# A change to a kernel

A Trainium2 kernel in raw Bass. Each change is traced through the code before it is run; then its result is given, and at the end why.

## The inputs

From the reference program:

~~~python
kernel_name = 'mk_macaron_d2_jaxref_r8_9b4be4'
~~~

The reference program's inputs, by name, type and shape:

~~~text
L0_attn_x: float32 [1, 2048, 128]
L0_attn_log_A: float32 [128, 64]
L0_attn_B_param: float32 [128, 64]
L0_attn_C_param: float32 [128, 64]
L0_attn_D_param: float32 [128]
L0_attn_log_dt: float32 [128]
L0_attn_ln_gamma: float32 [128]
L0_attn_ln_beta: float32 [128]
L0_attn_W_out: float32 [128, 128]
L0_attn_b_out: float32 [128]
L0_ffn_wqkv: float32 [2, 128, 1536]
L0_ffn_q_scale: float32 [2, 64]
L0_ffn_k_scale: float32 [2, 64]
L0_ffn_wo: float32 [2, 512, 128]
L0_ffn_ln_g: float32 [2, 128]
L0_ffn_ln_b: float32 [2, 128]
L0_ffn_w1: float32 [2, 128, 682]
L0_ffn_b1: float32 [2, 682]
L0_ffn_w2: float32 [2, 341, 128]
L0_ffn_b2: float32 [2, 128]
L1_attn_u_w: float32 [256, 128]
L1_attn_u_b: float32 [256]
L1_attn_v_w: float32 [256, 128]
L1_attn_v_b: float32 [256]
L1_attn_o_w: float32 [128, 256]
L1_attn_o_b: float32 [128]
L1_attn_t_zero: float32 [8, 1]
L1_attn_t_pos: float32 [8, 255]
L1_ffn_w_router: float32 [128, 8]
L1_ffn_w1: float32 [8, 128, 512]
L1_ffn_b1: float32 [8, 512]
L1_ffn_w2: float32 [8, 512, 128]
L1_ffn_b2: float32 [8, 128]
~~~

## The kernel

This version passes the check below. Parts that the changes do not touch are left out, as marked.

~~~python
from contextlib import ExitStack
import numpy as np
import concourse.bass as bass
from concourse import mybir
F32 = mybir.dt.float32
BF16 = mybir.dt.bfloat16
U32 = mybir.dt.uint32
I32 = mybir.dt.int32
ALU = mybir.AluOpType
ACT = mybir.ActivationFunctionType
AX = mybir.AxisListType
P = 128
T = 2048
DM = 128
C = 512
NCH = T // C
# ... lines 17 to 20 left out
HID = int(DM * 4 * 2 / 3)
# ... lines 22 to 25 left out
NE, MH = 8, 512
MB = MH // P
VW = DH + 1
NT = 2 * T // P + NE - 1
ROW = DM + 1
REGION = T
SLOTS = NE * REGION + (NT + 1) * P
# ... lines 33 to 38 left out
def shape_constants():
# ... lines 40 to 60 left out
    centre = ident - 1.0 / DM
    mean = np.full((P, P), 1.0 / DM)
# ... lines 63 to 67 left out
    expert = np.tile(np.arange(NE)[None, :], (P, 1))
    earlier = (i[:, None] < i[None, :]) * 1.0
# ... lines 70 to 73 left out
    cols = [ident, centre, mean, heads, flip, taps, decays, expert, back,
# ... lines 75 to 79 left out
WA_COLS = 3 * INNER + HP * DM + NPRM_A
WM_COLS = 2 * HID + 3 * DM + NPRM_M
SSM_COLS = 3 * NS + 5 + 3 * DM + DM
KTB, KTN = 9, 4
KT_PIECES = L // KTN
PICK_STEPS, RANK_STEPS, MAP_STEPS = 5, 8, 22
UO_BANK = (3, 0, 6, 1)
STEPS = HP * 2 * NCH
ROUNDS = STEPS + 2 * HP
def macaron_kernel(nc, ins, out, stages="FSFMUM"):
    with ExitStack() as ctx:
        arena = ctx.enter_context(nc.sbuf_tensor("arena", [P, 53200], F32))
        top = [0]
        def cols(n):
            a = arena[:, top[0]:top[0] + n]
            top[0] += n
            return a
        def sem(name):
            return ctx.enter_context(nc.semaphore(name))
        X = cols(T)
        YA, YB = cols(T + 4), cols(T + 4)
        H2 = cols(T)
        rot0 = top[0]
# ... lines 103 to 108 stand in the diff
        SSMP = cols(SSM_COLS + DM + DM // 2)
        work = top[0]
        ident, centre, mean, heads_sum, flip = [CST[:, k * P:(k + 1) * P] for k in range(5)]
        o = 5 * P
        taps, decays, expert_id = CST[:, o:o + L], CST[:, o + L:o + 2 * L], CST[:, o + 2 * L:o + 2 * L + NE]
        o += 2 * L + NE
        back, eps_c, tiny_c, unshift_c, zero_c, floor_c = [CST[:, o + k:o + k + 1] for k in range(6)]
        o += 6
        earlier, ones = CST[:, o:o + P], CST[:, o + P:o + 2 * P]
# ... lines 118 to 124 left out
        w_o = [w[:, 3 * INNER:3 * INNER + HP * DM].rearrange("p (h n) -> p h n", h=HP) for w in WA]
        prm_a = [w[:, WA_COLS - NPRM_A:WA_COLS] for w in WA]
        w1 = [w[:, 0:2 * HID] for w in WM]
        w2 = [w[:, 2 * HID:2 * HID + 3 * DM].rearrange("p (k n) -> p k n", k=3) for w in WM]
# ... lines 129 to 131 left out
        for n in (NS, NS, NS, 1, 1, 1, 1, 1, DM, DM, DM, DM, DM, DM // 2):
# ... lines 133 to 162 left out
        assert o + 3 * C <= 2 * NE * MH
        a_c, cb, edt, a_t, cb_t = log_a, prm_b, log_dt, log_a_t, prm_b_t
        DD = DM // 2
        flat = lambda a: a.rearrange("p a b -> p (a b)")
        KC = HC[:, 0:2 * L - 1]
        KT = arena[:, work + C:work + 3 * C].rearrange("p (b t n) -> p b t n", b=4, t=KTN)
        WOUT = ta.rearrange("p (j n) -> p j n", j=4)
        E = [a.rearrange("p (d n) -> p d n", n=NS) for a in (YA[:, 0:T], arena[:, work + 13 * C:work + 17 * C])]
        UH = [a.rearrange("p (d c) -> p d c", c=NL) for a in (TA.rearrange("p b k n -> p (b k n)"), OT.rearrange("p h n -> p (h n)"))]
        A64 = YM[:, 0:T].rearrange("p (d c) -> p d c", c=NL)
        YS = YA[:, 0:T].rearrange("p (i a) -> p i a", a=DM // 4)
# ... lines 174 to 180 stand in the diff
        RSTD = cols(T // P)
        PRE = cols((T // P + 1) * NE).rearrange("p (t e) -> p t e", e=NE)
        OH = cols(T // P * 2 * NE).rearrange("p (t k e) -> p t k e", k=2, e=NE)
        TOPI = cols(T // P * NE).bitcast(U32).rearrange("p (t e) -> p t e", e=NE)
        RSUM = cols(T // P)
        SLOTF = by_tile(2)
        SLOT = cols(T // P * 2).bitcast(U32).rearrange("p (t k) -> p t k", k=2)
        CNT, HAVE, LAST, FIRST, ROW0, FILL = [cols(NE) for _ in range(6)]
        OVER = cols(NE * T // P).rearrange("p (e t) -> p e t", e=NE)
        MAPA, MAPB = [cols(NT * NE).rearrange("p (s e) -> p s e", e=NE) for _ in range(2)]
# ... lines 191 to 199 left out
        B1E = cols(4 * MB).rearrange("p (b n) -> p b n", b=4)
        YO = cols(4 * DM).rearrange("p (b n) -> p b n", b=4)
        DST = cols(4).bitcast(U32)
        YC = cols(2 * T).rearrange("p (k t n) -> p k t n", k=2, n=DM)
        UV = cols(8 * C).rearrange("p (b k n) -> p b k n", b=2, k=4)
        WU = cols(2 * 256 + 2 * DM + 7)
# ... lines 206 to 210 left out
        MW1, MW2 = R[:, 0:NE * MH], R[:, NE * MH:2 * NE * MH]
        ZEROS = YM[:, 4:4 + SLOTS * ROW // P // CLEARS]
        banks = ctx.enter_context(nc.psum_tensor("banks", [P, 8 * C], F32))
        bank = [banks[:, i * C:(i + 1) * C] for i in range(8)]
        bank01 = banks[:, 0:2 * C]
        a_dram = nc.dram_tensor("ssm_a", [DM, NS], F32, kind="Internal")
# ... lines 217 to 219 left out
        outs_dram = nc.dram_tensor("moe_outs", [2 * T + NT * P, DM], F32, kind="Internal")
# ... lines 221 to 225 left out
        v_carry, v_shift, moe_w_in, moe_s_in, unit_in, x_out = [sem(n) for n in (
            "v_carry", "v_shift", "moe_w_in", "moe_s_in", "unit_in", "x_out")]
        table_dve, table_act, kt_prod, kt_weighed, kt_sum, kt_exp, kt_done, gt_prod, gt_exp, gt_done = [sem(n) for n in (
            "table_dve", "table_act", "kt_prod", "kt_weighed", "kt_sum", "kt_exp", "kt_done", "gt_prod", "gt_exp", "gt_done")]
        x_base = sem("x_base")
        mask_done, pool_init, x_ffn, x_ssm, x_unit = [sem(n) for n in (
            "mask_done", "pool_init", "x_ffn", "x_ssm", "x_unit")]
# ... lines 233 to 238 left out
        wrc, router_mm, pick_dve, rank_mm, rank_dve, xtok_mm, tok_dve, tok_act, xtok_done = [sem(n) for n in (
            "wrc", "router_mm", "pick_dve", "rank_mm", "rank_dve", "xtok_mm", "tok_dve", "tok_act", "xtok_done")]
# ... lines 241 to 251 left out
        proj, cos_done, sin_done, rot_sum, halo, sq_done, ss_mm, ss_log, ss_rstd, unit_done = [sem(n) for n in (
            "proj", "cos_done", "sin_done", "rot_sum", "halo", "sq_done", "ss_mm", "ss_log", "ss_rstd", "unit_done")]
# ... lines 254 to 267 left out
        for kind in stages:
            plan.append((kind, norms, seen[kind]))
            norms += {"F": 1, "S": 0, "M": 1, "U": 0}[kind] * NCH
            seen[kind] += 1
        def uses(b, run, t):
            return run * len(range(b, NT, 4)) + len(range(b, t, 4))
        def decay_piece(q):
            return slice(L * (1 - q % 2), L * (2 - q % 2)), DD * (q % 2) + 16 * (q // 2)
# ... lines 276 to 282 stand in the diff
        def ssm_norm(c, p):
            return SN_ORDER.index((c, p)) + 1
        def x_whole(eng, k):
            if k == 0:
                for c in range(NCH):
                    eng.wait_ge(x_in[c], 16)
                return
            kind, _, run = plan[k - 1]
            if kind == "F":
                eng.wait_ge(x_ffn, NCH * (run + 1))
            elif kind == "S":
                eng.wait_ge(x_ssm, NCH)
            elif kind == "M":
# ... lines 296 to 333 left out
        def _(sp):
            for c in range(NCH):
                sp.dma_start(X[:, c * C:(c + 1) * C], ins["x"][:, c * C:(c + 1) * C]).then_inc(x_in[c], 16)
            sp.wait_ge(x_in[1], 16)
            sp.dma_start(ROT[:, :, 0:C], ins["rot"][:, :, 0:C]).then_inc(rot_in[0], 16)
            sp.dma_start(OT[:, 0:3].rearrange("p h n -> p (h n)"), ins["mask"]).then_inc(mask_in, 16)
            sp.dma_start(ROT[:, :, C:2 * C], ins["rot"][:, :, C:2 * C]).then_inc(rot_in[1], 16)
            sp.dma_start(WM[0], ins["wm"][0]).then_inc(wm_in[0], 16)
            sp.dma_start(SSMP[:, 0:SSM_COLS], ins["ssm"][:, 0:SSM_COLS]).then_inc(ssm_in, 16)
            for c in range(2, NCH):
# ... lines 344 to 349 stand in the diff
                    sp.dma_start(flat(E[k])[L * h:L * (h + 1)], rows.partition_broadcast(L)).then_inc(e_in[k], 16)
            def load_toeplitz():
                for h in range(2):
                    sp.dma_start(TG[L * h:L * (h + 1), DD * h:DD * (h + 1), :],
                                 bass.AP(kernel_dram.ap().tensor, DD * h * (2 * L - 1), [[1, L], [2 * L - 1, DD], [1, L]])
                                 ).then_inc(toeplitz_in, 16)
            def load_wout():
                for q in range(4):
                    for j in range(4):
                        d0 = DD * (j // 2) + j % 2
                        sp.dma_start(WOUT[32 * q:32 * (q + 1), j], ins["ssm"][d0:d0 + DD - 1:2, SSM_COLS:SSM_COLS + DM]).then_inc(wout_in, 16)
            def load_experts():
                sp.dma_start(MW1, ins["mw1"]).then_inc(moe_w_in, 16)
                sp.dma_start(MW2, ins["mw2"]).then_inc(moe_w_in, 16)
            for k, (kind, norm0, run) in enumerate(plan):
# ... lines 365 to 393 left out
                    sp.wait_ge(unit_done, STEPS)
                    sp.wait_ge(pt_mm, 2 * STEPS)
                    load_decays(1)
                    sp.wait_ge(kernel_out, 16)
                    sp.wait_ge(o_mm, 2 * STEPS)
                    sp.wait_ge(hm_done, 3 * (2 * NCH - 1))
                    load_toeplitz()
                if kind == "M":
# ... lines 402 to 408 stand in the diff
                        sp.wait_ge(hm_done, 3 * (4 * NCH - 1))
                        load_experts()
                    sp.wait_ge(rows_out, 2 * T // P * 16 * (run + 1))
                    sp.wait_ge(map_dve, MAP_STEPS * (run + 1))
                    for t in range(NT):
                        g = run * NT + t
                        row = sp.value_load(TILE_ROWI[0:1, t:t + 1], min_val=0, max_val=SLOTS - P)
                        if t >= 4:
# ... lines 417 to 419 left out
                    if run == 0:
                        sp.dma_start(WU, ins["unit"]).then_inc(unit_in, 16)
# ... lines 422 to 431 left out
        def _(pe):
            mm = nc.tensor.matmul
            give_credit(pe, [ln_cen, ln_var])
            def ssm_centred(c, p):
# ... lines 436 to 441 left out
                mm(bank[SN_CEN[c]], centre, (X, YB)[p][:, c * C:(c + 1) * C], start=True, stop=True).then_inc(sn_cen, 1)
            def ssm_variance(c, p):
# ... lines 444 to 446 left out
                mm(bank[SN_VAR], mean, sq[:, (i - 1) % 2], start=True, stop=True).then_inc(sn_var, 1)
            def ssm_transpose(c):
                pe.wait_ge(sn_out, ssm_norm(c, 1))
                for k in range(8):
                    at = c * C + k * L
                    for h in range(2):
                        rows = slice(DD * h, DD * (h + 1))
                        last = mm(bank[SN_CEN[c]][rows, k * DD:(k + 1) * DD], H2[rows, at:at + L], ident[rows, rows], start=True, stop=True)
                last.then_inc(u_mm, 1)
            def first_centred(n0, c, run):
# ... lines 457 to 459 left out
                    pe.wait_ge(x_in[c], 16)
                mm(bank[LN_CEN[c]][:], centre, X[:, c * C:(c + 1) * C], start=True, stop=True).then_inc(ln_cen, 1)
            def first_variance(n0, c):
                need(pe, ln_sq, n0 + c + 1)
                mm(bank[LN_VAR[c]][:], mean, MSQ if c else sq[:, 0], start=True, stop=True).then_inc(ln_var, 1)
            def centred(src, c, to=None):
                mm(bank[c if to is None else to][:], centre, src[:, c * C:(c + 1) * C], start=True, stop=True).then_inc(ln_cen, 1)
            def variance(n0, c, to=None):
# ... lines 468 to 477 stand in the diff
                last.then_inc(router_mm, 1)
            def token_rows(moe, c):
                for t in range(TILES):
                    at = c * C + t * P
                    last = mm(bank[MX_TOK[moe][c]][:, t * P:(t + 1) * P], X[:, at:at + P], centre, start=True, stop=True)
                last.then_inc(xtok_mm, 1)
            def rank(moe, c):
                pe.wait_ge(pick_dve, PICK_STEPS * (NCH * moe + c + 1))
                mine = MINE[:, c * TILES:(c + 1) * TILES].rearrange("p t e -> p (t e)")
                n = TILES * NE
                to = bank[MX_RANK[moe][c]]
                mm(to[:, n:2 * n], earlier, mine, start=True, stop=True)
                mm(to[:, 2 * n:3 * n], ones, mine, start=True, stop=True).then_inc(rank_mm, 1)
            def ffn(norm0, run):
                def project(s, n):
# ... lines 493 to 501 left out
                    for k in range(2):
                        w0 = k * INNER + hp * P
                        mm(bank[k], w_qkv[d][:, w0:w0 + P], src, start=True, stop=True).then_inc(proj, 1)
                def transpose_out(s, n, at, to=7):
                    pe.wait_ge(o_norm, 2 * n + 2)
                    if to == 7:
                        bank7_read(pe, run, at)
                    for t in range(TILES):
                        last = nc.tensor.transpose(bank[to][:, t * P:(t + 1) * P], ON[:, n % 2, t], ident)
                    last.then_inc(ot_mm, 1)
                def masks(s, n):
# ... lines 513 to 518 stand in the diff
                            h = slice(e * DH, (e + 1) * DH)
                            mm(bank[3 + e][r * WIN:(r + 1) * WIN, :], IDENTB[h, h], MASK[h, kind * C:(kind + 1) * C],
                               start=True, stop=False, skip_group_check=True)
                def scores(s, n):
                    hp = s % HP
                    pe.wait_ge(unit_done, n + 1)
                    for w in range(2 * TILES):
                        r0, c0 = WIN * (w % 2), P * (w // 2)
                        for e in range(2):
                            p0 = e * DH
                            keys = KP[p0:p0 + DH, hp, w * WIN:w * WIN + P].rearrange("p (b n) -> p b n", b=2)
                            last = mm(bank[3 + e][r0:r0 + WIN, c0:c0 + P].rearrange("p (b n) -> p b n", b=2),
# ... lines 531 to 533 left out
                def values(s, n, e):
# ... lines 535 to 541 left out
                    if True:
                        pe.wait_ge(pt_evac, 2 * n + e + 1)
                        for w in range(2 * TILES):
                            t, r0 = w // 2, WIN * (w % 2)
                            last = mm(bank[5 + e][r0:r0 + WIN, t * VW:(t + 1) * VW], PRT[:, e, w * WIN:(w + 1) * WIN],
                                      (VS if w % 2 == 0 else V)[:, t, 2 * hp + e, :], start=True, stop=True)
                        last.then_inc(o_mm, 1)
                def square_sum(s, n):
                    pe.wait_ge(sq_done, n + 1)
                    bank2_read(pe, run, s)
                    for j in range(4):
                        last = mm(bank[2][32 * j:32 * j + 32, 0:256], heads_sum[:, 48:80], SQ[:, 256 * j:256 * j + 256],
                                  start=True, stop=True)
                    last.then_inc(ss_mm, 1)
                def project_v(g, s):
                    d, c, gg = g // NCH, g % NCH, 2 * NCH * run + g
                    for t in range(TILES):
                        if t == 0:
                            pe.wait_ge(ss_log, STEPS * run + s + 1)
                        elif t == 1:
# ... lines 562 to 568 left out
                        mm(bank[(2, 7)[t % 2]][:], (YA, YM)[d][:, x0:x0 + P], w_qkv[d][:, 2 * INNER:],
# ... lines 570 to 576 left out
                def output(g, s):
                    d, gg = g // NCH, 2 * NCH * run + g
                    pe.wait_ge(ot_evac, HP * (gg + 1))
                    for hp in range(HP):
                        last = mm(bank[7 if s < STEPS else 0][:], w_o[d][:, hp], OT[:, hp], start=(hp == 0), stop=(hp == HP - 1))
                    last.then_inc(wo_mm, 1)
                def mlp_norm(g, s):
# ... lines 584 to 586 left out
                    mm(bank[7][:], centre, YB[:, c * C:(c + 1) * C], start=True, stop=True).then_inc(mn_cen, 1)
# ... lines 588 to 593 left out
                    mm(bank[2][:], mean, MSQ, start=True, stop=True).then_inc(mn_var, 1)
# ... lines 595 to 600 left out
                def last_centred():
                    gg = 2 * NCH * (run + 1) - 1
                    pe.wait_ge(yb_ready, gg + 1)
                    mm(bank[5][:], centre, YB[:, (NCH - 1) * C:NCH * C], start=True, stop=True).then_inc(mn_cen, 1)
                def last_variance():
                    gg = 2 * NCH * (run + 1) - 1
                    pe.wait_ge(mn_sq, gg + 1)
                    mm(bank[6][:], mean, MSQ, start=True, stop=True).then_inc(mn_var, 1)
                def hidden(g, s, j):
# ... lines 610 to 620 left out
                    mm(bank[2][0:m, :], w1[d][:, HID + k0:HID + k0 + m], HN, start=True, stop=True).then_inc(g_mm, 1)
# ... lines 622 to 625 left out
                    mm(bank[7][0:m, :], w1[d][:, k0:k0 + m], HN, start=True, stop=True).then_inc(a_mm, 1)
                def last_hidden(j):
# ... lines 628 to 632 left out
                    elif j == 1:
# ... lines 634 to 636 left out
                    mm(bank[gb][0:m, :], w1[1][:, HID + k0:HID + k0 + m], HN, start=True, stop=True).then_inc(g_mm, 1)
                    if j == 2:
                        pe.wait_ge(hm_done, 3 * gg + 1)
                    mm(bank[ab][0:m, :], w1[1][:, k0:k0 + m], HN, start=True, stop=True).then_inc(a_mm, 1)
                def mlp_output(g, s):
# ... lines 642 to 645 left out
                    else:
                        after(pe, mlp_out, gg)
                    for j, (k0, m) in enumerate(HBLK):
                        last = mm(bank[2][:], w2[d][0:m, j], HM[0:m, j], start=(j == 0), stop=(j == 2))
                    last.then_inc(w2_mm, 1)
                for s in range(STEPS + 1):
                    n, hp, g = STEPS * run + s, s % HP, s // HP
                    if s < STEPS:
                        project(s, n)
# ... lines 655 to 661 stand in the diff
                        first_centred(norm0, 1, run)
                    if s >= 4:
                        transpose_out(s - 4, n - 4, s)
                    filled = g >= 2 and hp in (1, 3) or hp == 2 and s >= 6
                    if s >= 3:
                        values(s - 3, n - 3, 0)
                    if filled:
                        values(s - 3, n - 3, 1)
                    if s < STEPS:
# ... lines 671 to 678 left out
                    elif s in (4, 5):
                        first_norm(s - 2, s)
                    elif s >= 3 and not filled:
# ... lines 682 to 689 left out
                    if hp == 3 and g >= 1:
                        output(g - 1, s)
                    if s >= 2:
                        transpose_scores(s - 2, n - 2)
                s, n = STEPS + 1, STEPS * (run + 1)
                if run:
                    route(0, 0)
                transpose_out(29, n - 3, s)
                masks(31, n - 1)
# ... lines 699 to 706 stand in the diff
                if run:
                    pe.wait_ge(xtok_done, 1)
                transpose_out(30, n - 2, s, 0)
                for e in range(2):
                    values(31, n - 1, e)
                if run:
                    pe.wait_ge(x_ffn, NCH + 2)
                    token_rows(0, 1)
                    route(0, 1)
                else:
                    ssm_centred(0, 0)
# ... lines 718 to 731 stand in the diff
                last_hidden(1)
                if not run:
                    ssm_variance(1, 0)
                last_hidden(2)
                if run:
                    pe.wait_ge(xtok_done, 3)
                    pe.wait_ge(rank_dve, 2 * RANK_STEPS)
                    pe.wait_ge(x_ffn, NCH + 3)
# ... lines 740 to 744 left out
            def ssm():
# ... lines 746 to 766 left out
                for dd in range(DD):
                    for h in range(2):
                        frm, to = slice(L * h, L * (h + 1)), slice(L * (1 - h), L * (2 - h))
                        at = dd % 16 * NL
                        last = mm(bank[4 + dd // 16][to, at + 1:at + NL], E[dd // (DD // 2)][frm, dd % (DD // 2), :],
# ... lines 772 to 776 left out
                for k in range(DM // 4):
                    if k % 8 == 0:
                        pe.wait_ge(state_scan, 2 + k // 4)
                    for j in range(4):
                        h, dd = j // 2, 2 * k + j % 2
                        last = mm(bank[k // 8][32 * j:32 * (j + 1), k % 8 * L:(k % 8 + 1) * L], UH[h][:, dd, :], TG[:, DD * h + dd, :],
# ... lines 783 to 787 left out
                for i in range(16):
                    for q in range(4):
                        last = mm(bank[4 + i // 4][32 * q:32 * (q + 1), i % 4 * P:(i % 4 + 1) * P],
# ... lines 791 to 794 left out
                for z in range(2):
                    pe.wait_ge(yt_evac, z + 1)
                    pe.wait_ge(yt_evac_dve, z + 1)
                    for j in range(4):
                        for q in range(4):
                            rows = slice(32 * q, 32 * (q + 1))
                            last = mm(bank[q][:, 256 * z:256 * (z + 1)], WOUT[rows, j], YT[rows, 8 * z:8 * z + 8, 32 * j:32 * (j + 1)],
                                      start=(j == 0), stop=(j == 3))
                    last.then_inc(wout_mm, 1)
            def mixture(norm0, moe):
                if moe == 0:
                    rank(0, 2)
# ... lines 807 to 809 left out
                    rank(0, 3)
                pe.wait_ge(moe_w_in, 32)
                pe.wait_ge(map_dve, MAP_STEPS * (moe + 1))
                def take(t, g):
# ... lines 814 to 816 left out
                    nc.tensor.transpose(bank[t % 2][:, 0:P], XG[:, t % 4, 0:DM], ident).then_inc(xt_mm, 1)
                def hidden(t, g):
# ... lines 819 to 822 left out
                    for j in range(MB):
                        last = mm(bank[2 + t % 2][:, j * P:(j + 1) * P], W1E[:, t % 2, j * P:(j + 1) * P], XT[:, t % 2],
                                  start=True, stop=True)
                    last.then_inc(h_mm, 1)
                def expert_out(t, g):
                    at = pe.value_load(TILE_EI[0:1, t:t + 1], min_val=0, max_val=NE - 1)
# ... lines 829 to 831 left out
                    for j in range(MB):
                        last = mm(bank[4 + t % 2][:, 0:DM], GT[:, t % 2, j * P:(j + 1) * P], MW2[:, bass.ds(at * MH + j * DM, DM)],
                                  start=(j == 0), stop=(j == MB - 1))
# ... lines 835 to 850 left out
            def combine(moe, c, to):
                pe.wait_ge(outs_in[c], 32 * (moe + 1))
                pe.wait_ge(diag_done, 2 * (NCH * moe + c + 1))
                for t in range(TILES):
                    for k in range(2):
                        last = mm(bank[to][:, t * P:(t + 1) * P], YC[:, k, c * TILES + t], DIAG[k][:, c * TILES + t],
                                  start=(k == 0), stop=(k == 1))
                last.then_inc(acc_mm, 1)
            def unit(mix):
# ... lines 860 to 863 left out
                def unit_centred(c):
                    pe.wait_ge(x_moe, c + 1)
                    mm(bank[4 + c % 2][:], centre, X[:, c * C:(c + 1) * C], start=True, stop=True).then_inc(sn_cen, 1)
                def unit_variance(c):
# ... lines 868 to 870 left out
                    mm(bank[6][:], mean, HC, start=True, stop=True).then_inc(sn_var, 1)
                def up(c, parts=range(4)):
# ... lines 873 to 875 left out
                    for k in parts:
# ... lines 877 to 881 left out
                        mm(bank[q % 3][:], WU[:, k * P:(k + 1) * P], H2[:, c * C:(c + 1) * C], start=True, stop=True).then_inc(uv_mm, 1)
                def down(c):
                    pe.wait_ge(gated, 2 * c + 2)
                    if c == 2:
                        pe.wait_ge(sn_log, SN0 + 2 * NCH)
                    for k in range(2):
                        last = mm(bank[UO_BANK[c]][:], WU[:, 4 * P + k * P:4 * P + (k + 1) * P], UV[:, c % 2, k],
                                  start=(k == 0), stop=(k == 1))
# ... lines 890 to 902 stand in the diff
                unit_variance(0)
                mixed(1)
                unit_centred(1)
                unit_variance(1)
# ... lines 907 to 935 stand in the diff
                elif kind == "S":
                    ssm()
                elif kind == "U":
                    unit(norm0)
                elif kind == "M":
                    mixture(norm0, run)
        @block.scalar
        def _(act):
# ... lines 944 to 1005 left out
            def tokens(moe, c):
                k = NCH * moe + c
                tt = slice(c * TILES, (c + 1) * TILES)
                act.wait_ge(tok_dve, 2 * k + 2)
                A(RSTD[:, tt], MOMENT[:, tt, 1], ACT.Ln, bias=eps_c).then_inc(tok_act, 1)
                act.wait_ge(tok_act, 2 * k + 1)
                A(RSTD[:, tt], RSTD[:, tt], ACT.Exp, scale=-0.5, bias=zero_c).then_inc(tok_act, 1)
                act.wait_ge(tok_act, 2 * k + 2)
                act.wait_ge(xtok_mm, k + 1)
                if moe and c == 0:
                    act.wait_ge(rows_out, 2 * T // P * 16 * moe)
                for t in range(TILES):
                    at = c * TILES + t
                    last = A(XTOK[:, 0, at, 0:DM], bank[MX_TOK[moe][c]][:, t * P:(t + 1) * P], ACT.Copy, scale=RSTD[:, at:at + 1])
                last.then_inc(xtok_done, 1)
                act.wait_ge(xtok_done, 2 * k + 1)
                A(XTOK[:, 1, tt, 0:DM], XTOK[:, 0, tt, 0:DM], ACT.Copy).then_inc(xtok_done, 1)
# ... lines 1023 to 1025 left out
            def ffn(norm0, run):
# ... lines 1027 to 1031 left out
                def copy_out(s, n):
                    d = s // (HP * NCH)
                    after(act, swap_in, 64 * n)
                    after(act, cos_done, n)
# ... lines 1036 to 1117 left out
                if run:
                    tokens(0, 0)
# ... lines 1120 to 1132 left out
                if run:
                    tokens(0, 1)
# ... lines 1135 to 1140 left out
                if run:
                    tokens(0, 2)
# ... lines 1143 to 1188 left out
            def mixture(norm0, moe):
                if moe == 0:
                    tokens(0, 3)
# ... lines 1192 to 1197 left out
                def gelu(t, g):
# ... lines 1199 to 1202 left out
                    for j in range(MB):
# ... lines 1204 to 1212 left out
            def unit(mix):
# ... lines 1214 to 1246 left out
                unit_logs(0)
                unit_square(1)
                unit_scale(0)
                unit_logs(1)
                unit_scale(1)
                silu(0)
                unit_square(2)
                silu(1)
# ... lines 1255 to 1265 stand in the diff
                tokens(1, 2)
                tokens(1, 3)
            act.dma_start(CST, ins["cst"]).then_inc(cst_in, 16)
            act.dma_start(WA[0], ins["wa"][0]).then_inc(wa_in[0], 16)
            log_exp_table()
            act.wait_ge(cst_in, 16)
            for k, (kind, norm0, run) in enumerate(plan):
                if kind == "F":
# ... lines 1274 to 1276 left out
                elif kind == "S":
                    ssm()
                elif kind == "M":
                    mixture(norm0, run)
                    log_exp_table()
                elif kind == "U":
                    unit(norm0)
        @block.vector
        def _(dve):
# ... lines 1286 to 1338 left out
                for p0, p1, shift in halves:
                    last = TT(YA[p0:p1, c * C + shift:(c + 1) * C + shift], bank[LN_CEN[c]][p0:p1, :], by[p0:p1], ALU.mult)
                last.then_inc(ln_out, 1)
            n = [0]
            def chained(instruction, s):
                instruction.then_inc(s, 1)
                n[0] += 1
                dve.wait_ge(s, n[0])
# ... lines 1347 to 1354 stand in the diff
                tt = slice(c * TILES, (c + 1) * TILES)
                if c == 0:
                    nc.vector.tensor_scalar(PRE[:, 0], expert_id, float(REGION), None, ALU.mult)
                dve.wait_ge(router_mm, k + 1)
                for t in range(TILES):
                    last = nc.vector.max(TOPL[:, c * TILES + t], part(moe, c, 0)[:, t])
                chained(last, pick_dve)
                for t in range(TILES):
                    at = c * TILES + t
                    last = nc.vector.max_index(TOPI[:, at], TOPL[:, at], part(moe, c, 0)[:, t])
                chained(last, pick_dve)
                chained(nc.vector.tensor_copy(IDXF[:, tt], TOPI[:, tt]), pick_dve)
                each = expert_id.unsqueeze(1).unsqueeze(1).to_broadcast([P, TILES, 2, NE])
                chained(TT(OH[:, tt], each, IDXF[:, tt, 0:2].unsqueeze(3).to_broadcast([P, TILES, 2, NE]), ALU.is_equal), pick_dve)
                chained(TT(MINE[:, tt], OH[:, tt, 0], OH[:, tt, 1], ALU.add), pick_dve)
                assert n[0] == PICK_STEPS * (k + 1)
            def moments(moe, c):
                k = NCH * moe + c
                dve.wait_ge(xtok_mm, k + 1)
                for t in range(TILES):
                    last = nc.vector.bn_stats(PART[:, c * TILES + t], bank[MX_TOK[moe][c]][:, t * P:(t + 1) * P])
                last.then_inc(tok_dve, 1)
                dve.wait_ge(tok_dve, 2 * k + 1)
                for t in range(TILES):
                    last = nc.vector.bn_aggr(MOMENT[:, c * TILES + t], PART[:, c * TILES + t])
                last.then_inc(tok_dve, 1)
            def gates_start(moe):
                dve.wait_ge(tok_act, 2 * NCH * (moe + 1))
                TT(GATE, TOPL, TOPL[:, :, 0:1].to_broadcast([P, T // P, NE]), ALU.subtract).then_inc(gate_step, 1)
                dve.wait_ge(gate_step, 6 * moe + 1)
                TT(GATE, GATE, wide(RSTD, NE), ALU.mult).then_inc(gate_step, 1)
# ... lines 1386 to 1392 left out
            def rank(moe, c):
                k = NCH * moe + c
                n[0] = RANK_STEPS * k
                tt = slice(c * TILES, (c + 1) * TILES)
                if moe and c == 0:
                    dve.wait_ge(rows_out, 2 * T // P * 16 * moe)
                nc.vector.tensor_copy(XTOK[:, :, tt, DM:DM + 1], pair_ids[:, :, tt].unsqueeze(3))
                dve.wait_ge(rank_mm, k + 1)
                for t in range(TILES):
                    at = c * TILES + t
                    chained(TT(PRE[:, at + 1], part(moe, c, 2)[:, t], PRE[:, at], ALU.add), rank_dve)
                chained(TT(PB[:, tt], part(moe, c, 1), PRE[:, tt], ALU.add), rank_dve)
                chained(TT(OH[:, tt], OH[:, tt], PB[:, tt].unsqueeze(2).to_broadcast([P, TILES, 2, NE]), ALU.mult), rank_dve)
                chained(nc.vector.tensor_reduce(SLOTF[:, tt], OH[:, tt], AX.X, ALU.add), rank_dve)
                chained(nc.vector.tensor_copy(SLOT[:, tt], SLOTF[:, tt]), rank_dve)
                assert n[0] == RANK_STEPS * (k + 1)
            def ffn(norm0, run):
# ... lines 1410 to 1435 left out
                def divide(n):
                    o = [bank[5 + e][:, 0:TILES * VW].rearrange("p (t n) -> p t n", n=VW) for e in range(2)]
                    after(dve, ot_mm, n - 1)
                    for e in range(2):
                        dve.wait_ge(o_mm, 2 * n + e + 1)
                        nc.vector.reciprocal(rec[:, e].unsqueeze(2), o[e][:, :, DH:VW]).then_inc(o_rec, 1)
                    for e in range(2):
                        dve.wait_ge(o_rec, 2 * n + e + 1)
                        TT(ON[:, n % 2, :, e * DH:(e + 1) * DH], o[e][:, :, 0:DH], wide(rec[:, e], DH), ALU.mult).then_inc(o_norm, 1)
# ... lines 1445 to 1490 left out
                for s in range(STEPS + 1):
# ... lines 1492 to 1505 left out
                    if s >= 3:
                        divide(n - 3)
# ... lines 1508 to 1516 left out
                        mlp_residual(g - 2, gg - 2)
                    if hp == 3 and g >= 1:
                        residual(g - 1, gg - 1)
                    if n == 7:
                        small_tables()
                    if 0 <= n - KTB - 3 < KT_PIECES:
                        tap_sum(n - KTB - 3)
                    if n == KTB + 3 + KT_PIECES:
# ... lines 1525 to 1539 stand in the diff
                    rank(0, 0)
                residual(7, gg - 1)
                if run:
                    pick(0, 1)
                gate(6, gg - 2, 1)
                if run:
                    moments(0, 1)
                gate(6, gg - 2, 2)
                mlp_norm(7, gg - 1)
                if run:
                    rank(0, 1)
# ... lines 1551 to 1556 left out
                if run:
                    pick(0, 2)
                    moments(0, 2)
# ... lines 1560 to 1607 left out
            def mixture(norm0, moe):
                def tile_map():
                    n[0] = MAP_STEPS * moe
                    chained(STT(out=CNT, in0=expert_id, scalar=-float(REGION), in1=PRE[:, T // P], op0=ALU.mult, op1=ALU.add), map_dve)
                    chained(TT(OVER, wide(CNT, T // P), across(counts, NE), ALU.is_gt), map_dve)
                    chained(nc.vector.tensor_reduce(HAVE, OVER, AX.X, ALU.add), map_dve)
                    chained(nc.vector.tensor_tensor_scan(LAST, ones[:, 0:NE], HAVE, 0.0, ALU.mult, ALU.add), map_dve)
# ... lines 1615 to 1617 left out
                    chained(TT(MAPA, wide(slot_ids, NE), across(LAST, NT), ALU.is_ge), map_dve)
                    chained(nc.vector.tensor_reduce(TILE_E, MAPA, AX.X, ALU.add), map_dve)
                    chained(nc.vector.tensor_scalar(TILE_E, TILE_E, float(NE - 1), None, ALU.min), map_dve)
                    chained(TT(MAPA, wide(TILE_E, NE), across(expert_id, NT), ALU.is_equal), map_dve)
# ... lines 1622 to 1628 left out
                    chained(nc.vector.tensor_scalar(SPARE, slot_ids, float(P), spare_row, ALU.mult, ALU.add), map_dve)
                    chained(STT(out=SPARE, in0=VALID, scalar=0.0, in1=SPARE, op0=ALU.is_equal, op1=ALU.mult), map_dve)
                    assert n[0] == MAP_STEPS * (moe + 1), n[0]
                if moe == 0:
                    rank(0, 2)
                    pick(0, 3)
                    moments(0, 3)
                    rank(0, 3)
                tile_map()
# ... lines 1638 to 1643 stand in the diff
                    if t >= 2:
                        dve.wait_ge(h_mm, g - 1)
                    if t >= 4:
                        dve.wait_ge(h_gelu, 4 * (g - 3))
                    nc.vector.tensor_copy(W1E[:, t % 2], MW1[:, bass.ds(expert[t] * MH, MH)])
                    nc.vector.tensor_copy(B1E[:, t % 4], MB1[:, bass.ds(expert[t] * MB, MB)]).then_inc(w1_done, 1)
                def out_bias(t, g):
                    dve.wait_ge(o2_mm, g + 1)
                    if t >= 4:
                        dve.wait_ge(outs_out[t % 4], uses(t % 4, moe, t) * 16)
                    TT(YO[:, t % 4], bank[4 + t % 2][:, 0:DM], MB2[:, bass.ds(expert[t] * DM, DM)], ALU.add).then_inc(y_done, 1)
                def destination(t, g):
# ... lines 1656 to 1658 left out
                    STT(out=DST[:, t % 4:t % 4 + 1], in0=XG[:, t % 4, DM:DM + 1], scalar=VALID[:, t:t + 1],
# ... lines 1660 to 1677 left out
            def unit(mix):
# ... lines 1679 to 1685 left out
                def scaled(c):
                    cc = slice(c * C, (c + 1) * C)
                    dve.wait_ge(rms_act, 3 * c + 3)
                    dve.wait_ge(sn_out, SN0 + c + 1)
                    TT(H2[:, cc], YB[:, cc], UT[c % 2], ALU.mult).then_inc(xn_done, 1)
# ... lines 1691 to 1695 left out
                def added(c):
                    cc = slice(c * C, (c + 1) * C)
                    dve.wait_ge(uo_mm, c + 1)
                    after(dve, x_unit, c)
                    STT(out=US, in0=bank[UO_BANK[c]][:], scalar=WU[:, 6 * P + 6:6 * P + 7], in1=YB[:, cc],
                        op0=ALU.add, op1=ALU.add).then_inc(unit_sum, 1)
                    dve.wait_ge(unit_sum, c + 1)
                    TT(X[:, cc], X[:, cc], US, ALU.add).then_inc(x_unit, 1)
                update(0, 0, 4)
                update(0, 1, 5)
                log_ratio(0)
                unit_normed(0)
                scaled(0)
                log_ratio(1)
                unit_normed(1)
# ... lines 1711 to 1746 stand in the diff
                    dve.wait_ge(mask_in, 16)
                    nc.vector.tensor_copy(MASK, OT[:, 0:3].rearrange("p h n -> p (h n)"))
                    nc.vector.tensor_copy(IDENTB, ident).then_inc(mask_done, 1)
                if kind == "F":
                    for y in (YB, YM):
                        last = nc.vector.memset(y[DH:P, 0:1], 0.0)
                    ffn(norm0, run)
                elif kind == "S":
                    ssm()
                elif kind == "M":
                    mixture(norm0, run)
                elif kind == "U":
                    unit(norm0)
        @block.gpsimd
        def _(pool):
            def mixture(moe):
                pool.wait_ge(rows_cleared, CLEARS * 16)
                for c in range(NCH):
                    k = NCH * moe + c
                    pool.wait_ge(xtok_done, 2 * k + 2)
                    pool.wait_ge(rank_dve, RANK_STEPS * (k + 1))
# ... lines 1768 to 1779 left out
            def cosine(s, n):
# ... lines 1781 to 1785 left out
                nc.gpsimd.tensor_tensor(TA[:, n % 2], RAW, ROTV[:, :, 0, c * C:(c + 1) * C], ALU.mult).then_inc(cos_done, 1)
            def rotated(s, n):
# ... lines 1788 to 1794 left out
                pool.wait_ge(cos_done, n + 1)
# ... lines 1796 to 1849 left out
def kernel(**inputs):
# ... lines 1851 to 1857 left out
    for l in range(2):
# ... lines 1859 to 1861 left out
        wo = a["L0_ffn_wo"][l].reshape(HP, P, DM).transpose(1, 0, 2).reshape(P, HP * DM)
        wa.append(np.concatenate([wqkv, wo,
                                  twice(qs), twice(turn(qs)), twice(ks), twice(turn(ks))], 1))
        w2 = np.zeros((3 * P, DM), np.float32)
# ... lines 1866 to 1868 left out
        wm.append(np.concatenate([a["L0_ffn_w1"][l], w2.reshape(3, P, DM).transpose(1, 0, 2).reshape(P, 3 * DM),
# ... lines 1870 to 1880 left out
    unit = np.concatenate([uw.T, vw.T, ow.T.reshape(2, P, DM).transpose(1, 0, 2).reshape(P, 2 * DM),
                           a["L1_attn_u_b"].reshape(2, P).T, a["L1_attn_v_b"].reshape(2, P).T,
                           heads_t0.reshape(2, P).T, col(a["L1_attn_o_b"])], 1)
    arrays = {
# ... lines 1885 to 1887 left out
        "mw2": a["L1_ffn_w2"].reshape(NE, MB, P, DM).transpose(2, 0, 1, 3),
        "mb1": a["L1_ffn_b1"].reshape(NE, MB, P).transpose(2, 0, 1).reshape(P, NE * MB),
        "mb2": a["L1_ffn_b2"].reshape(1, NE * DM), "mwr": a["L1_ffn_w_router"],
# ... lines 1891 to 1893 left out
    ins = {k[3:]: nc.dram_tensor(k, v.shape, F32, kind="ExternalInput").ap() for k, v in arrays.items()}
    out = nc.dram_tensor("out_0", (DM, T), F32, kind="ExternalOutput").ap()
    macaron_kernel(nc, ins, out)
    r = run_bass_kernel_spmd(nc, [arrays], core_ids=[0])
    return np.ascontiguousarray(r.results[0]["out_0"].T).reshape(1, T, DM)
~~~

## The check

Each version is built for the chip and then run in the instruction-level simulator with its race detector on. The run must end, and the outputs must be finite and agree with the reference within bounds. A version can fail by a data race, a semaphore race, a deadlock, NaN or inf, wrong values, a read of memory that it has not written, or a refusal by the build. The simulator fills memory that was never written with NaN and refuses most reads of bytes that still belong to an earlier tile.

## Change 1, to the kernel above

~~~diff
--- before.py
+++ after.py
@@ -103,6 +103,7 @@
         ROT = cols(4 * T).rearrange("p (k t) -> p k t", k=4)
         WA, WM = [cols(WA_COLS) for _ in range(2)], [cols(WM_COLS) for _ in range(2)]
         CST = cols(7 * P + 2 * L + NE + 6 + 3 * T // P + NT + 2)
+        WR, WRC = cols(NE), cols(NE)
         MASK = cols(3 * C // 2).bitcast(BF16)
         IDENTB = cols(P // 2).bitcast(BF16)
         R = cols(2 * NE * MH)
@@ -174,7 +175,7 @@
         YT = arena[:, work + 13 * C:work + 17 * C].rearrange("p (i n) -> p i n", n=P)
         GL7 = arena[:, work + 17 * C:work + 20 * C].rearrange("p (k n) -> p k n", k=3)
         top[0] = rot0
-        MB1, MB2, WR, WRC = cols(NE * MB), cols(NE * DM), cols(NE), cols(NE)
+        MB1, MB2 = cols(NE * MB), cols(NE * DM)
         by_tile = lambda n: cols(T // P * n).rearrange("p (t e) -> p t e", e=n)
         PB, MINE, TOPL, IDXF, GATE = [by_tile(NE) for _ in range(5)]
         PART, MOMENT = by_tile(6), by_tile(2)
@@ -276,7 +277,7 @@
         LN_CEN, LN_VAR = (4, 6, 7, 7), (5, 5, 2, 2)
         LN_STEP = {1: 1, 4: 2, 5: 3}
         MLP_LAST = ((0, 5), (6, 7), (0, 5))
-        MX_TOK, MX_RANK = [(0, 3, 3, 7), (7, 7, 7, 7)], [(1, 4, 4, 6), (3, 4, 5, 3)]
+        MX_TOK, MX_RANK = [(0, 3, 3, 7), (7, 7, 3, 7)], [(1, 4, 4, 6), (3, 4, 5, 4)]
         SN0 = 2 * NCH
         SN_ORDER = [(0, 0), (1, 0), (0, 1), (1, 1), (2, 0), (2, 1), (3, 0), (3, 1)]
         SN_CEN, SN_VAR = (3, 4, 7, 3), 1
@@ -344,6 +345,7 @@
                 sp.dma_start(ROT[:, :, c * C:(c + 1) * C], ins["rot"][:, :, c * C:(c + 1) * C]).then_inc(rot_in[c], 16)
             sp.dma_start(WA[1], ins["wa"][1]).then_inc(wa_in[1], 16)
             sp.dma_start(WM[1], ins["wm"][1]).then_inc(wm_in[1], 16)
+            sp.dma_start(WR, ins["mwr"]).then_inc(wrc, 16)
             def load_decays(k):
                 for h in range(2):
                     rows = a_dram.ap()[DD * h + DD // 2 * k:DD * h + DD // 2 * (k + 1)].rearrange("d n -> (d n)").unsqueeze(0)
@@ -402,7 +404,6 @@
                     if run == 0:
                         sp.wait_ge(sin_done, 2 * STEPS)
                         sp.wait_ge(cos_done, 2 * STEPS)
-                        sp.dma_start(WR, ins["mwr"]).then_inc(moe_s_in, 16)
                         sp.dma_start(MB1, ins["mb1"]).then_inc(moe_s_in, 16)
                         sp.dma_start(MB2, ins["mb2"].partition_broadcast(P)).then_inc(moe_s_in, 16)
                         sp.wait_ge(o_mm, 4 * STEPS)
@@ -468,10 +469,10 @@
                 need(pe, ln_sq, n0 + (c + 1))
                 mm(bank[4 + c if to is None else to][:], mean, sq[:, c % 2], start=True, stop=True).then_inc(ln_var, 1)
             def centred_router():
-                pe.wait_ge(moe_s_in, 48)
-                mm(bank[1][:, 0:NE], centre, WR, start=True, stop=True).then_inc(wrc, 1)
+                pe.wait_ge(wrc, 16)
+                mm(bank[7][:, 0:NE], centre, WR, start=True, stop=True).then_inc(wrc, 1)
             def route(moe, c):
-                pe.wait_ge(wrc, 2)
+                pe.wait_ge(wrc, 18)
                 for t in range(TILES):
                     at = c * C + t * P
                     last = mm(bank[MX_RANK[moe][c]][:, t * NE:(t + 1) * NE], X[:, at:at + P], WRC, start=True, stop=True)
@@ -513,6 +514,8 @@
                     c = s // HP % NCH
                     if n == 0:
                         pe.wait_ge(mask_done, 1)
+                    if n == STEPS:
+                        pe.wait_ge(wrc, 18)
                     after(pe, pt_evac, 2 * n)
                     for r, kind in ((0, 0 if c else 2), (1, 1)):
                         for e in range(2):
@@ -655,7 +658,6 @@
                     elif run:
                         pe.wait_ge(copied, 2 * n)
                         pe.wait_ge(sq_done, n)
-                        centred_router()
                         pe.wait_ge(x_ffn, NCH + 1)
                         token_rows(0, 0)
                     if s == 1:
@@ -699,8 +701,6 @@
                 values(30, n - 2, 0)
                 scores(31, n - 1)
                 values(30, n - 2, 1)
-                if run:
-                    rank(0, 0)
                 transpose_scores(31, n - 1)
                 hidden(6, s, 0)
                 pe.wait_ge(copied, 2 * n)
@@ -718,14 +718,16 @@
                     ssm_centred(1, 0)
                 pe.wait_ge(ot_evac, n - 1)
                 transpose_out(31, n - 1, s, 0)
+                if run:
+                    rank(0, 0)
                 output(7, s)
                 hidden(6, s, 1)
-                if run:
-                    rank(0, 1)
                 last_centred()
                 hidden(6, s, 2)
                 last_variance()
-                if not run:
+                if run:
+                    rank(0, 1)
+                else:
                     ssm_variance(0, 0)
                 mlp_output(6, s)
                 last_hidden(0)
@@ -890,13 +892,15 @@
                     last.then_inc(uo_mm, 1)
                 def enter(c):
                     pe.wait_ge(x_unit, c + 1)
-                    if c:
-                        pe.wait_ge(xtok_done, 2 * NCH + 2 * c - 1)
+                    if c == 2:
+                        pe.wait_ge(rank_dve, RANK_STEPS * (NCH + 1))
+                    elif c:
+                        pe.wait_ge(xtok_done, 2 * NCH + (1 if c == 1 else 3))
                     token_rows(1, c)
                     if c in (1, 2):
                         pe.wait_ge(sn_out, SN0 + c + 2)
                     elif c == 3:
-                        pe.wait_ge(rank_dve, RANK_STEPS * (NCH + 1))
+                        pe.wait_ge(rank_dve, RANK_STEPS * (NCH + 2))
                     route(1, c)
                 mixed(0)
                 unit_centred(0)
@@ -907,29 +911,31 @@
                 mixed(2)
                 up(0)
                 unit_centred(2)
+                down(0)
                 mixed(3)
                 up(1)
+                enter(0)
                 unit_variance(2)
-                down(0)
                 unit_centred(3)
                 down(1)
-                enter(0)
+                rank(1, 0)
                 unit_variance(3)
+                enter(1)
                 up(2, range(3))
-                rank(1, 0)
-                enter(1)
+                rank(1, 1)
                 up(2, range(3, 4))
                 up(3)
-                rank(1, 1)
                 down(2)
                 down(3)
                 enter(2)
+                rank(1, 2)
                 enter(3)
-                rank(1, 2)
                 rank(1, 3)
             pe.wait_ge(cst_in, 16)
             for k, (kind, norm0, run) in enumerate(plan):
                 if kind == "F":
+                    if run:
+                        centred_router()
                     first_centred(norm0, 0, run)
                     first_variance(norm0, 0)
                     ffn(norm0, run)
@@ -1255,11 +1261,11 @@
                 log_exp_table()
                 unit_logs(2)
                 unit_square(3)
+                tokens(1, 0)
                 unit_scale(2)
-                tokens(1, 0)
                 unit_logs(3)
+                tokens(1, 1)
                 unit_scale(3)
-                tokens(1, 1)
                 silu(2)
                 silu(3)
                 log_exp_table()
@@ -1347,8 +1353,8 @@
             w = TILES * NE
             part = lambda moe, c, m: bank[MX_RANK[moe][c]][:, m * w:(m + 1) * w].rearrange("p (t e) -> p t e", e=NE)
             def centred_router():
-                dve.wait_ge(wrc, 1)
-                nc.vector.tensor_copy(WRC, bank[1][:, 0:NE]).then_inc(wrc, 1)
+                dve.wait_ge(wrc, 17)
+                nc.vector.tensor_copy(WRC, bank[7][:, 0:NE]).then_inc(wrc, 1)
             def pick(moe, c):
                 k = NCH * moe + c
                 n[0] = PICK_STEPS * k
@@ -1525,15 +1531,14 @@
                         taps_end()
                 n, gg = STEPS * (run + 1), 2 * NCH * (run + 1)
                 normalise(31, n - 1)
-                if run:
-                    dve.wait_ge(cos_done, n)
-                    centred_router()
-                    moments(0, 0)
                 maximum(n - 1)
                 subtract(n - 1)
                 if run:
+                    dve.wait_ge(cos_done, n)
+                    moments(0, 0)
+                divide(n - 2)
+                if run:
                     pick(0, 0)
-                divide(n - 2)
                 divide(n - 1)
                 gate(6, gg - 2, 0)
                 if run:
@@ -1638,6 +1643,7 @@
                 gates_start(moe)
                 g0 = NT * moe
                 dve.wait_ge(moe_w_in, 32)
+                dve.wait_ge(moe_s_in, 32)
                 expert = {}
                 def weights(t, g):
                     expert[t] = dve.value_load(TILE_EI[0:1, t:t + 1], min_val=0, max_val=NE - 1)
@@ -1711,36 +1717,38 @@
                 update(0, 2, 4)
                 scaled(1)
                 gates(0)
+                added(0)
                 update(0, 3, 5)
-                added(0)
                 gates(1)
+                moments(1, 0)
+                pick(1, 0)
                 log_ratio(2)
                 unit_normed(2)
+                rank(1, 0)
                 added(1)
                 scaled(2)
-                moments(1, 0)
-                pick(1, 0)
                 log_ratio(3)
                 unit_normed(3)
-                scaled(3)
                 moments(1, 1)
                 pick(1, 1)
-                rank(1, 0)
+                scaled(3)
+                rank(1, 1)
                 gates(2)
-                rank(1, 1)
                 gates(3)
                 added(2)
                 added(3)
                 pick(1, 2)
                 moments(1, 2)
+                rank(1, 2)
                 pick(1, 3)
                 moments(1, 3)
-                rank(1, 2)
                 rank(1, 3)
             dve.wait_ge(cst_in, 16)
             for k, (kind, norm0, run) in enumerate(plan):
                 if kind == "F":
                     nc.vector.memset(YA[DH:P, 0:1], 0.0)
+                    if run:
+                        centred_router()
                 if kind == "F":
                     norm_chunks(norm0, shifted, [0])
                 if k == 0:
~~~

### Trace

1. The diff in order, without judgement.
- WR, WRC: 16 permanent columns after CST, no longer in the overlay starting at `rot0`.
- MX_TOK[1][2] goes from bank 7 to 3; MX_RANK[1][3] from 3 to 4.
- SP: the `mwr` load moves to the start and signals `wrc` by 16; `moe_s_in` now totals 32.
- PE `centred_router`: waits `wrc` 16, writes bank 7; `route` waits 18; `masks` gains a wait at n == STEPS.
- PE end of second F: router call removed, rank(0,0) and rank(0,1) later.
- PE unit: enter, rank and down reordered, with new waits. The router product moves to the start of the second F.
- ACT unit: tokens(1,0) and tokens(1,1) earlier.
- DVE: router copy moved; moments(0,0) and pick(0,0) later; new wait `moe_s_in` 32; unit order changed.

2. Can the `wrc` waits be met by the wrong increments? The DMA brings 16. PE's product issues only after 16 and makes 17. DVE waits 17, copies, and makes 18. Each increment follows the previous value, so 16, 17 and 18 each have one meaning. The Trainium skill on DMA says only the full 16 means the data landed, and advises a dedicated semaphore. Here every other increment lies behind that full count, so none can fill in for a missing DMA part. No deadlock: SP issues the load before anything in its plan loop.

3. Who writes WR and WRC before they are read? The DMA `sp.dma_start(WR, ins["mwr"])` writes [128, 8]; `tensor_copy(WRC, bank[7][:, 0:NE])` writes WRC; `route` waits 18. The columns are fresh, so no ROT reader stands in the way. The arena total cannot be formed from the printed lines; growth is 64 bytes per partition while the overlay shrinks by as much.

4. Is bank 7 free at the start of the second F? S comes before it; its `bank[4 + i // 4]` reaches bank 7 for i = 12..15. PE then waits `yt_evac` 2 and `yt_evac_dve` 2 at z = 1, both readers, and the final products use banks 0 to 3. Next writes to bank 7 after the router: DVE copies before `norm_chunks(norm0, shifted, [0])` in its strict FIFO, and a projection needs that norm's result; `masks` also waits 18. Closed.

5. The removed router pulled in waits: DVE's old wait led back through `moe_s_in` 48 to SP's `sin_done` and `cos_done` at 2*STEPS = 64. Does moments(0,0) still write PART, over ROT, only after the sine reads? DVE retains `cos_done` n = 64. normalise(31) stands before it in DVE, and its input is the rotated sum of step 31, which contains the sine product. The inner lines are left out, but the waits that carry that data dependence order the last sine read. MB1 and MB2 keep SP's guards, and the new `dve.wait_ge(moe_s_in, 32)` equals two loads.

6. End of F, does the later moments(0,0) close a cycle? DVE: normalise(31), maximum(31), subtract(31), moments(0,0), divide(30), pick(0,0), divide(31). PE token_rows(0,0) comes before route(0,0), so xtok_mm 1 is available. maximum(31) needs scores(31), which is before PE's `pe.wait_ge(xtok_done, 1)`. One danger: scores(31) follows values(30, 0), which needs an evacuation of step 30. If that evacuation is done by ACT after tokens(0,0), tokens would wait for moments, moments for maximum, maximum for scores, scores for values. ACT's lines 1036 to 1117 are left out; the print shows tokens(0,0) after them, which does not decide it. This stays a residual risk.

7. rank(0,0) on PE follows transpose_out(31), which needs divide(31); pick(0,0) is before divide(31). DVE's rank(0,0) is after gate(6, 0), whose hidden(6, s, 0) is earlier. rank(0,1) on PE needs pick(0,1), which DVE does after residual(7); output(7) and last_variance precede the PE call. DVE's rank(0,1) comes after mlp_norm(7), which needs last_variance. No cycle there.

8. Unit banks. PE: down(0) bank 3, enter(0) token rows bank 7 and route bank 3 after `x_unit` 1, so added(0) has read bank 3. enter(1): bank 7 after `xtok_done` 9, which is tokens(1,0)'s first copy and follows moments(1,0); route bank 4 after `sn_out` SN0+3, which is unit_normed(2), behind unit_square(2) through variance(2). enter(2): bank 3 after `rank_dve` 40 = 8*5, the last step of DVE's rank(1,0), after its reads of the bank; route bank 5 after SN0+4. enter(3): bank 7 after `xtok_done` 11, tokens(1,1)'s read; bank 4 after `rank_dve` 48, rank(1,1)'s last step, after its reads of the bank. All match the new tables.

9. Is bank 3 of token rows (1,2) free when mixture 1 writes it with hidden(1)? ACT tokens(1,2) reads it; XG comes from rows scattered after `xtok_done` of every chunk, and take precedes hidden. `map_dve` 44 puts DVE's reads before. Closed.

10. Unit order, deadlock test. DVE added(0) needs down(0), which needs gates(0), just before. mixed(3) then feeds update(3). gates(1) needs silu(1), from up(1), before enter(0). moments(1,0) and pick(1,0) need enter(0). tokens(1,0) on ACT follows unit_square(3), which needs unit_centred(3), behind variance(2): available. rank(1,0) needs PE after down(1), available by gates(1). scaled(2) needs unit_scale(2), behind tokens(1,0), whose moments came earlier. moments(1,1) needs enter(1), whose waits are `x_unit` 2, 9 and SN0+3: the first and the last are earlier on DVE, and the 9 comes from ACT's tokens(1,0), whose moments came earlier. tokens(1,1) then unit_scale(3) then scaled(3), after moments(1,1): fine. rank(1,1) needs PE past up(2, range(3)), which needs scaled(2). Part 3 needs silu(2), free of rank(1,1). rank(1,2) on PE precedes enter(3), and on DVE precedes pick(1,3): consistent.

11. Counters: PRE chains 0, 1, 2, 3 in order; `n[0]` is reset by each pick and rank, and both semaphores climb by chunk. moments keep chunk order. up(2) uses bank 0 for q = 9, where down(1) lay; enter(1) has waited `x_unit` 2.

12. No fault is established. The riskiest new access is the token rows of chunk 2 in bank 3, closed by `pe.wait_ge(rank_dve, RANK_STEPS * (NCH + 1))`. The unseen ACT order of step 6 is the main doubt, a possible deadlock, followed by the mixed-source `wrc`. The forecast is a pass.

Verdict before the run: it passes the check (chance of passing: 69 in 100).

### Result

The version passed the check. It also gave the right result on a Trainium2 chip.

## Why change 1 passed

A near version failed with a data race:

~~~text
PsumBankConflict: PSUM bank conflict (core 0): DVE READ(banks) and the earlier PE WRITE(banks) both use PSUM bank 3, partitions 0-31, and nothing orders them: the earlier instruction is PE instruction #2321 and engine DVE is only synchronized with PE instructions through #2320.
Prior Instruction I-5156 :  PE Matmult wait:S[wrc]>=16 out=[dt.float32@banks_set+1536:[[4096, 128], [1, 8]]] in=[dt.float32@arena_set+23773:[[53200, 128], [1, 8]], dt.float32@arena_set+22774:[[53200, 128], [1, 128]]] start_tensor_calc=True stop_tensor_calc=True tile_size=(128, 128) tile_position=(0, 0)  update:S[wrc]++1
[cut]
~~~

From that version to this one:

~~~diff
--- before.py
+++ after.py
@@ -471,5 +471,5 @@
             def centred_router():
                 pe.wait_ge(wrc, 16)
-                mm(bank[3][:, 0:NE], centre, WR, start=True, stop=True).then_inc(wrc, 1)
+                mm(bank[7][:, 0:NE], centre, WR, start=True, stop=True).then_inc(wrc, 1)
             def route(moe, c):
                 pe.wait_ge(wrc, 18)
@@ -1355,5 +1355,5 @@
             def centred_router():
                 dve.wait_ge(wrc, 17)
-                nc.vector.tensor_copy(WRC, bank[3][:, 0:NE]).then_inc(wrc, 1)
+                nc.vector.tensor_copy(WRC, bank[7][:, 0:NE]).then_inc(wrc, 1)
             def pick(moe, c):
                 k = NCH * moe + c
~~~

The easiest place to break is the router product, now first in the second F. PE reaches it straight after the S stage, and its only wait is `pe.wait_ge(wrc, 16)`, a weight load that orders it after no reader of a bank. The S stage's last products go to `bank[q]`, banks 0 to 3.

The near version wrote `bank[3][:, 0:NE]`. Its message names a DVE read of bank 3 and the earlier PE Matmult waiting on `S[wrc]>=16`, #2321, with DVE synchronized through #2320 only. DVE's own router copy waits `wrc` 17, so it cannot be that reader. #2320 is likely the final output product and the reader likely the S stage's residual, whose lines are left out.

`mm(bank[7][:, 0:NE], centre, WR, ...)` avoids this. Bank 7 held `bank[4 + i // 4]` for i = 12 to 15, and PE waits `yt_evac` 2 and `yt_evac_dve` 2 before its last products. The deciding rule, in the Trainium skill's PSUM page and the message, is that two engines may not use one bank and quadrant unordered.

The trace in hindsight. The forecast was right. Step 4 decided it: it placed the S stage's last products in banks 0 to 3 and closed bank 7 with the two evacuation counts of 2. The `masks` wait that step 4 also names stands before writes to `bank[3 + e]`, banks 3 and 4; it adds nothing to the closing of bank 7, since the projection before it already needs the norm that DVE computes after its copy. Step 12 ranked the chunk-2 token rows in bank 3 as the riskiest access, whereas the near run shows the router's bank was the tighter choice. Steps 4, 5, 6 and 10 rest partly on left-out lines: the evacuations, the sine chain, ACT's order and part 3 of `up`. The pass settles the deadlock doubt of step 6 and the mixed-source `wrc` doubt of step 12 for the simulator; the chip run gave the right result.

To carry over. When a matmul is hoisted to a stage boundary, list which PSUM banks the previous stage's last results still occupy for another engine, and check that the hoisted matmul's own waits, or earlier waits on its queue, cover those readers.
